# Prefetch distance of the scatter row numbers in the first layer's extra-tile loop on GpSimd

A Trainium2 kernel in raw Bass, reviewed for correctness before it was run.

## The reference

~~~python
import numpy as np
import jax
import jax.numpy as jnp
def _softmax(x, axis=-1):
    return jax.nn.softmax(x, axis=axis)
def _gelu(x):
    return jax.nn.gelu(x, approximate=True)
def _silu(x):
    return jax.nn.silu(x)
def _sigmoid(x):
    return jax.nn.sigmoid(x)
def _layernorm(x, axis=-1, eps=1e-05):
    m = jnp.mean(x, axis=axis, keepdims=True)
    v = jnp.var(x, axis=axis, keepdims=True)
    return (x - m) / jnp.sqrt(v + eps)
def _scatter_add(tgt, idx, src, axis=0):
    return tgt.at[idx].add(src)
def _segment_sum(src, seg, n):
    return jax.ops.segment_sum(src, seg, n)
kernel_name = 'mk_adaln_ffn_d2_seqx_r8_19e266'
def setup_inputs(seed: int=0):
    np.random.seed(seed)
    _w = jnp.asarray
    def _rec_inputs():
        import jax
        import jax.numpy as jnp
        _rk = jax.random.key(seed)
        x = 7.22e-05 + 1 * jax.random.normal(jax.random.fold_in(_rk, 1), (16, 128, 128), jnp.float32)
        _lenS = 128 - jax.random.randint(jax.random.fold_in(_rk, 7), (16,), 0, max(1, 128 // 4) + 1, jnp.int32)
        _lenS2 = 128 - jax.random.randint(jax.random.fold_in(_rk, 8), (16,), 0, max(1, 128 // 4) + 1, jnp.int32)
        fside_BxSxS_0 = 4.13588e-05 + 0.999923 * jax.random.normal(jax.random.fold_in(_rk, 11), (16, 128, 128), jnp.float32)
        itok_B_18_1004 = jax.random.randint(jax.random.fold_in(_rk, 12), (16,), 18, 1005, jnp.int32)
        itok_B_0_2 = jax.random.randint(jax.random.fold_in(_rk, 13), (16,), 0, 3, jnp.int32)
        return (x, fside_BxSxS_0, itok_B_18_1004, itok_B_0_2)
    x, fside_BxSxS_0, itok_B_18_1004, itok_B_0_2 = _rec_inputs()
    def _L0_cond_setup():
        import jax, jax.numpy as jnp
        import numpy as np
        B, L1, L2, DIN, DOUT, H = (8, 128, 128, 128, 128, 16)
        DH = DOUT // H
        SCALE = 1.0 / np.sqrt(DH).astype(np.float32)
        key = jax.random.key(seed)
        ks = jax.random.split(key, 13)
        s = 0.02
        return {'seq1': jax.random.normal(ks[0], (B, L1, DIN), jnp.float32), 'seq2': jax.random.normal(ks[1], (B, L2, DIN), jnp.float32), 'seq_len1': jax.random.randint(ks[2], (B,), 1, L1 + 1, jnp.int32), 'Wq': jax.random.normal(ks[3], (DIN, DOUT), jnp.float32) * s, 'bq': jnp.zeros((DOUT,), jnp.float32), 'Wk': jax.random.normal(ks[4], (DIN, DOUT), jnp.float32) * s, 'bk': jnp.zeros((DOUT,), jnp.float32), 'Wv': jax.random.normal(ks[5], (DIN, DOUT), jnp.float32) * s, 'bv': jnp.zeros((DOUT,), jnp.float32), 'Wo': jax.random.normal(ks[6], (DOUT, DOUT), jnp.float32) * s, 'bo': jnp.zeros((DOUT,), jnp.float32), 'b_prev': jax.random.normal(ks[7], (1, 1, DIN), jnp.float32) * s, 'b_self': jax.random.normal(ks[8], (1, 1, DIN), jnp.float32) * s}
    _L0_cond_all = _L0_cond_setup()
    _L0_cond_in = {k: v for k, v in _L0_cond_all.items() if k in ('Wq', 'bq', 'Wk', 'bk', 'Wv', 'bv', 'Wo', 'bo', 'b_prev', 'b_self')}
    del _L0_cond_all
    def _L0_ffn_setup():
        import jax, jax.numpy as jnp
        import numpy as np
        from jax import lax
        D_MODEL = 128
        D_FF = 512
        NUM_EXPERTS = 24
        TOP_K = 2
        key = jax.random.key(seed)
        ks = jax.random.split(key, 7)
        s1 = 1.0 / np.sqrt(D_MODEL)
        s2 = 1.0 / np.sqrt(D_FF)
        x = jax.random.normal(ks[0], (2, 128, D_MODEL), dtype=jnp.float32)
        gate_w = jax.random.uniform(ks[1], (D_MODEL, NUM_EXPERTS), jnp.float32, -s1, s1)
        gate_b = jax.random.uniform(ks[2], (NUM_EXPERTS,), jnp.float32, -s1, s1)
        w1 = jax.random.uniform(ks[3], (NUM_EXPERTS, D_MODEL, D_FF), jnp.float32, -s1, s1)
        b1 = jax.random.uniform(ks[4], (NUM_EXPERTS, D_FF), jnp.float32, -s1, s1)
        w2 = jax.random.uniform(ks[5], (NUM_EXPERTS, D_FF, D_MODEL), jnp.float32, -s2, s2)
        b2 = jax.random.uniform(ks[6], (NUM_EXPERTS, D_MODEL), jnp.float32, -s2, s2)
        return {'x': x, 'gate_w': gate_w, 'gate_b': gate_b, 'w1': w1, 'b1': b1, 'w2': w2, 'b2': b2}
    _L0_ffn_all = _L0_ffn_setup()
    _L0_ffn_in = {k: v for k, v in _L0_ffn_all.items() if k in ('gate_w', 'gate_b', 'w1', 'b1', 'w2', 'b2')}
    del _L0_ffn_all
    def _L1_cond_setup():
        import jax, jax.numpy as jnp
        import numpy as np
        NEG_INF = -1e+30
        key = jax.random.key(seed)
        k1, k2, k3, k4, k5 = jax.random.split(key, 5)
        B, S, D, A = (16, 128, 128, 32)
        hidden = jax.random.normal(k1, (B, S, D), dtype=jnp.float32)
        W1 = jax.random.normal(k2, (D, A), dtype=jnp.float32) / np.sqrt(D)
        b1 = jax.random.normal(k3, (A,), dtype=jnp.float32) * 0.01
        v = jax.random.normal(k4, (A,), dtype=jnp.float32) / np.sqrt(A)
        prompt_type_ids = jax.random.randint(k5, (B,), 0, 3, dtype=jnp.int32)
        return {'hidden': hidden, 'W1': W1, 'b1': b1, 'v': v, 'prompt_type_ids': prompt_type_ids}
    _L1_cond_all = _L1_cond_setup()
    _L1_cond_in = {k: v for k, v in _L1_cond_all.items() if k in ('W1', 'b1', 'v')}
    del _L1_cond_all
    def _L1_ffn_setup():
        import jax, jax.numpy as jnp
        import numpy as np
        B, S, D = (1, 256, 128)
        E, K, F = (8, 2, 176)
        NS = 2
        SCALE = 2.5
        def _swiglu_mlp(x, wg, wu, wd):
            return jax.nn.silu(x @ wg) * (x @ wu) @ wd
        key = jax.random.key(seed)
        ks = jax.random.split(key, 8)
        s = 0.02
        return {'hidden_states': jax.random.normal(ks[0], (B, S, D), jnp.float32), 'gate_w': jax.random.normal(ks[1], (E, D), jnp.float32) * s, 'w_gate': jax.random.normal(ks[2], (E, D, F), jnp.float32) * s, 'w_up': jax.random.normal(ks[3], (E, D, F), jnp.float32) * s, 'w_down': jax.random.normal(ks[4], (E, F, D), jnp.float32) * s, 'sw_gate': jax.random.normal(ks[5], (D, F * NS), jnp.float32) * s, 'sw_up': jax.random.normal(ks[6], (D, F * NS), jnp.float32) * s, 'sw_down': jax.random.normal(ks[7], (F * NS, D), jnp.float32) * s}
    _L1_ffn_all = _L1_ffn_setup()
    _L1_ffn_in = {k: v for k, v in _L1_ffn_all.items() if k in ('gate_w', 'w_gate', 'w_up', 'w_down', 'sw_gate', 'sw_up', 'sw_down')}
    del _L1_ffn_all
    return {'x': x, 'fside_BxSxS_0': fside_BxSxS_0, 'itok_B_18_1004': itok_B_18_1004, 'itok_B_0_2': itok_B_0_2, 'L0_cond_Wq': _L0_cond_in['Wq'], 'L0_cond_bq': _L0_cond_in['bq'], 'L0_cond_Wk': _L0_cond_in['Wk'], 'L0_cond_bk': _L0_cond_in['bk'], 'L0_cond_Wv': _L0_cond_in['Wv'], 'L0_cond_bv': _L0_cond_in['bv'], 'L0_cond_Wo': _L0_cond_in['Wo'], 'L0_cond_bo': _L0_cond_in['bo'], 'L0_cond_b_prev': _L0_cond_in['b_prev'], 'L0_cond_b_self': _L0_cond_in['b_self'], 'L0_ffn_gate_w': _L0_ffn_in['gate_w'], 'L0_ffn_gate_b': _L0_ffn_in['gate_b'], 'L0_ffn_w1': _L0_ffn_in['w1'], 'L0_ffn_b1': _L0_ffn_in['b1'], 'L0_ffn_w2': _L0_ffn_in['w2'], 'L0_ffn_b2': _L0_ffn_in['b2'], 'L1_cond_W1': _L1_cond_in['W1'], 'L1_cond_b1': _L1_cond_in['b1'], 'L1_cond_v': _L1_cond_in['v'], 'L1_ffn_gate_w': _L1_ffn_in['gate_w'], 'L1_ffn_w_gate': _L1_ffn_in['w_gate'], 'L1_ffn_w_up': _L1_ffn_in['w_up'], 'L1_ffn_w_down': _L1_ffn_in['w_down'], 'L1_ffn_sw_gate': _L1_ffn_in['sw_gate'], 'L1_ffn_sw_up': _L1_ffn_in['sw_up'], 'L1_ffn_sw_down': _L1_ffn_in['sw_down']}
def reference(x, fside_BxSxS_0, itok_B_18_1004, itok_B_0_2, L0_cond_Wq, L0_cond_bq, L0_cond_Wk, L0_cond_bk, L0_cond_Wv, L0_cond_bv, L0_cond_Wo, L0_cond_bo, L0_cond_b_prev, L0_cond_b_self, L0_ffn_gate_w, L0_ffn_gate_b, L0_ffn_w1, L0_ffn_b1, L0_ffn_w2, L0_ffn_b2, L1_cond_W1, L1_cond_b1, L1_cond_v, L1_ffn_gate_w, L1_ffn_w_gate, L1_ffn_w_up, L1_ffn_w_down, L1_ffn_sw_gate, L1_ffn_sw_up, L1_ffn_sw_down):
    import jax
    import jax.numpy as jnp
    def _L0_cond_ref(seq1, seq2, seq_len1, Wq, bq, Wk, bk, Wv, bv, Wo, bo, b_prev, b_self):
        import jax, jax.numpy as jnp
        import numpy as np
        B, L1, L2, DIN, DOUT, H = (8, 128, 128, 128, 128, 16)
        DH = DOUT // H
        SCALE = 1.0 / np.sqrt(DH).astype(np.float32)
        b, l1, _ = seq1.shape
        l2 = seq2.shape[1]
        query = seq2 + b_self
        key = jnp.concatenate([seq1 + b_prev, seq2 + b_self], 1)
        value = jnp.concatenate([seq1, seq2], 1)
        q = (query @ Wq + bq).reshape(b, l2, H, DH).transpose(0, 2, 1, 3)
        k = (key @ Wk + bk).reshape(b, l1 + l2, H, DH).transpose(0, 2, 1, 3)
        v = (value @ Wv + bv).reshape(b, l1 + l2, H, DH).transpose(0, 2, 1, 3)
        score_prev = jnp.einsum('bhqd,bhkd->bhqk', q, k[:, :, :l1]) * SCALE
        score_self = (q * k[:, :, l1:]).sum(-1, keepdims=True) * SCALE
        mask = jnp.arange(l1)[None, :] < seq_len1[:, None]
        score_prev = jnp.where(mask[:, None, None, :], score_prev, -jnp.inf)
        score = jnp.concatenate([score_prev, score_self], -1)
        weights = jax.nn.softmax(score, axis=-1)
        attn = jnp.einsum('bhqk,bhkd->bhqd', weights[..., :-1], v[:, :, :l1])
        attn = attn + weights[..., -1:] * v[:, :, l1:]
        attn = attn.transpose(0, 2, 1, 3).reshape(b, l2, H * DH)
        return attn @ Wo + bo
    def _L0_ffn_ref(x, gate_w, gate_b, w1, b1, w2, b2):
        import jax, jax.numpy as jnp
        import numpy as np
        from jax import lax
        D_MODEL = 128
        D_FF = 512
        NUM_EXPERTS = 24
        TOP_K = 2
        gate_scores = jnp.einsum('bsd,de->bse', x, gate_w) + gate_b
        topk_val, topk_idx = lax.top_k(gate_scores, TOP_K)
        sparse_gates = jax.nn.softmax(topk_val, axis=-1)
        combine = jnp.sum(jax.nn.one_hot(topk_idx, NUM_EXPERTS, dtype=x.dtype) * sparse_gates[..., None], axis=-2)
        h = jax.nn.gelu(jnp.einsum('bsd,edf->besf', x, w1) + b1[None, :, None, :], approximate=False)
        y = jnp.einsum('besf,efd->besd', h, w2) + b2[None, :, None, :]
        out = jnp.einsum('bse,besd->bsd', combine, y)
        return out + x
    def _L1_cond_ref(hidden, W1, b1, v, prompt_type_ids):
        import jax, jax.numpy as jnp
        import numpy as np
        NEG_INF = -1e+30
        B, S, D = hidden.shape
        attn_in = jnp.tanh(jnp.einsum('bsd,da->bsa', hidden, W1) + b1)
        scores = jnp.einsum('bsa,a->bs', attn_in, v)
        idx = jnp.arange(S)
        j = idx[:, None]
        l = idx[None, :]
        prefix_m = l <= j
        postfix_m = l >= j
        cloze_m = l != j
        pt = prompt_type_ids[:, None, None]
        mask = jnp.where(pt == 0, prefix_m[None], jnp.where(pt == 1, postfix_m[None], cloze_m[None]))
        masked_scores = jnp.where(mask, scores[:, None, :], NEG_INF)
        p = jax.nn.softmax(masked_scores, axis=-1)
        cnt = jnp.sum(mask, axis=-1).astype(hidden.dtype)
        pooled = jnp.einsum('bjl,bld->bjd', p, hidden) / cnt[..., None]
        return pooled
    def _L1_ffn_ref(hidden_states, gate_w, w_gate, w_up, w_down, sw_gate, sw_up, sw_down):
        import jax, jax.numpy as jnp
        import numpy as np
        B, S, D = (1, 256, 128)
        E, K, F = (8, 2, 176)
        NS = 2
        SCALE = 2.5
        def _swiglu_mlp(x, wg, wu, wd):
            return jax.nn.silu(x @ wg) * (x @ wu) @ wd
        identity = hidden_states
        x = hidden_states.reshape(-1, hidden_states.shape[-1])
        T = x.shape[0]
        logits = x.astype(jnp.float32) @ gate_w.astype(jnp.float32).T
        scores = jax.nn.softmax(logits, axis=-1)
        topk_w, topk_i = jax.lax.top_k(scores, K)
        topk_w = topk_w / (topk_w.sum(-1, keepdims=True) + 1e-20) * SCALE
        combine = jnp.zeros((T, E), jnp.float32).at[jnp.arange(T)[:, None], topk_i].set(topk_w)
        g = jax.nn.silu(jnp.einsum('td,edf->etf', x, w_gate)) * jnp.einsum('td,edf->etf', x, w_up)
        expert_out = jnp.einsum('etf,efd->etd', g, w_down)
        y = jnp.einsum('te,etd->td', combine, expert_out).astype(x.dtype)
        y = y.reshape(identity.shape)
        return y + _swiglu_mlp(identity, sw_gate, sw_up, sw_down)
    x = x + _L0_ffn_ref(_L0_cond_ref(x, fside_BxSxS_0, itok_B_18_1004, L0_cond_Wq, L0_cond_bq, L0_cond_Wk, L0_cond_bk, L0_cond_Wv, L0_cond_bv, L0_cond_Wo, L0_cond_bo, L0_cond_b_prev, L0_cond_b_self), L0_ffn_gate_w, L0_ffn_gate_b, L0_ffn_w1, L0_ffn_b1, L0_ffn_w2, L0_ffn_b2)
    x = x + _L1_ffn_ref(_L1_cond_ref(x, L1_cond_W1, L1_cond_b1, L1_cond_v, itok_B_0_2), L1_ffn_gate_w, L1_ffn_w_gate, L1_ffn_w_up, L1_ffn_w_down, L1_ffn_sw_gate, L1_ffn_sw_up, L1_ffn_sw_down)
    return x
_drawn_inputs = setup_inputs
def setup_inputs(seed=0):
    import zlib
    import numpy as np
    out = dict(_drawn_inputs(seed))
    spreads = {'L0_cond_bq': (0.0, 0.8),
     'L0_cond_bk': (0.0, 2.0),
     'L0_cond_bv': (0.0, 0.1),
     'L0_cond_bo': (0.0, 0.1)}
    factors = {'fside_BxSxS_0': 8.0,
     'L0_cond_Wq': 8.0,
     'L0_cond_Wk': 8.0,
     'L0_cond_Wv': 6.225,
     'L0_cond_b_prev': 8.0,
     'L0_cond_b_self': 8.0,
     'L0_ffn_gate_b': 3.371,
     'L0_ffn_w1': 4.445,
     'L0_ffn_b1': 5.646,
     'L0_ffn_w2': 3.397,
     'L0_ffn_b2': 8.826,
     'L1_cond_W1': 8.0,
     'L1_cond_b1': 200.0,
     'L1_cond_v': 8.0,
     'L1_ffn_gate_w': 8.0,
     'L1_ffn_w_gate': 8.0,
     'L1_ffn_w_up': 8.0,
     'L1_ffn_w_down': 8.0,
     'L1_ffn_sw_gate': 8.0,
     'L1_ffn_sw_up': 8.0,
     'L1_ffn_sw_down': 8.0}
    for name, (base, spread) in spreads.items():
        noise = np.random.default_rng([zlib.crc32(name.encode()), seed]).standard_normal(out[name].shape)
        drawn = base * np.exp(spread * noise) if base else spread * noise
        out[name] = jnp.asarray(drawn.astype(out[name].dtype))
    for name, factor in factors.items():
        out[name] = (out[name] * factor).astype(out[name].dtype)
    return out
~~~

## The kernel before

This version passed the check below.

Parts that the change does not touch are left out, as marked.

~~~python
from contextlib import ExitStack
import concourse.bass as bass
from concourse import mybir
ALU = mybir.AluOpType
ACT = mybir.ActivationFunctionType
AX_X = mybir.AxisListType.X
F32 = mybir.dt.float32
BF16 = mybir.dt.bfloat16
I32 = mybir.dt.int32
U32 = mybir.dt.uint32
P = 128
B = 16
H = 16
DH = P // H
NG, NJ = 4, 4
SCALE = float(DH) ** -0.5
BIG = 1.0e30
E0, F0 = 24, 512
C0 = F0 // P
RUNS = B + 1
REGION = RUNS * P
RING = 4
TABLE_TILE = 5
RUNS0 = 32
REGION0 = RUNS0 * P
EARLY = 12
DROP = float(2 ** 16)
EXTRA_MIN = B * 2 - E0
EXTRA_MAX = B * 2
EXTRA = EXTRA_MAX + 1
YROWS = B * P * 2 + 1
E1, F1 = 8, 176
FS = 2 * F1
FR = F1 - P
NSH = [(0, 128), (128, 128), (256, 96)]
NS1 = len(NSH)
RW = P + 2
TILES1 = B * P * 2 // P + E1
RING1 = 8
LEVELS1 = 2 * B // 2
WORDS1 = (TILES1 + 2) // 3
FILL_TILES = 14
FILLS = 10
XS_TILES = FILLS * FILL_TILES
YS1 = B * P * 2
A1 = 32
ROUTE_SCALE = 2.5
BLK = 4
NB = B // BLK
W = BLK * P
def attention_moe_kernel(nc, a, out, xs0_dram, ys_dram, xs1_dram, ys1_dram):
    ctx = ExitStack()
    with ctx:
        def sb(name, shape, dt=F32):
            return ctx.enter_context(nc.sbuf_tensor(name, shape, dt))
        def bank(name):
            return ctx.enter_context(nc.psum_tensor(name, [P, 512], F32))
        def sem(name):
            return ctx.enter_context(nc.semaphore(name))
        banks = [bank(f"bank{i}") for i in range(8)]
        ident = sb("ident", [P, P])
        identb = sb("identb", [P, P], BF16)
        before = sb("before", [P, P], BF16)
        onesb = sb("onesb", [P, P], BF16)
        ind = sb("ind", [P, H])
        ind_order = sb("ind_order", [P, H])
        headmask = sb("headmask", [P, NJ])
        iota_e = sb("iota_e", [P, E0])
        iota_p = sb("iota_p", [P, 1])
        iota_k = sb("iota_k", [P, P])
        region_of = sb("region_of", [P, E0])
        ints = sb("ints", [P, 2 * B], I32)
        lens_i, types_i = ints[:, 0:B], ints[:, B:2 * B]
        lens = sb("lens", [P, B])
        haslen = sb("haslen", [P, B])
        keymask = sb("keymask", [P, B])
        types = sb("types", [P, B])
        is_pre = sb("is_pre", [P, B])
        is_post = sb("is_post", [P, B])
        is_cloze = sb("is_cloze", [P, B])
        count = sb("count", [P, B])
# ... lines 82 to 129 left out
        ws = [sb(f"ws{i}", [P, H]) for i in range(2)]
        ps = [sb(f"ps{i}", [P, NJ, P]) for i in range(2)]
        pT = [sb(f"pT{i}", [P, NJ * P]) for i in range(2)]
        den, rec = sb("den", [P, H]), sb("rec", [P, H])
        t1, t2 = sb("t1", [P, P]), sb("t2", [P, P])
        att = [sb(f"att{i}", [P, P]) for i in range(2)]
        attT = [sb(f"attT{i}", [P, P]) for i in range(2)]
        rows_all = sb("rows_all", [P, 2, B, RW])
        rows = [rows_all[:, k, :, :] for k in range(2)]
        lg = sb("lg", [P, E0])
        top8 = sb("top8", [P, 8])
        topi = sb("topi", [P, 8], U32)
        topf = sb("topf", [P, 2])
        picked = [sb(f"picked{i}", [P, E0], BF16) for i in range(2)]
        onehot = sb("onehot", [P, B, 2, E0])
        gap = sb("gap", [P, B])
        held = sb("held", [P, E0])
        rank = sb("rank", [P, E0])
        rsel = sb("rsel", [P, 2, E0])
        slotf = sb("slotf", [P, B, 2])
        slots = sb("slots", [P, B, 2], U32)
        gelu_warm = sb("gelu_warm", [P, 1])
        g1, g2, eg = sb("g1", [P, B]), sb("g2", [P, B]), sb("eg", [P, B])
        cnt, cnt4 = sb("cnt", [P, E0]), sb("cnt4", [P, E0])
        most4 = sb("most4", [P, 1])
        ntf = sb("ntf", [P, E0])
        nti = sb("nti", [P, E0], I32)
        incl = sb("incl", [P, E0])
        below, under = sb("below", [P, E0]), sb("under", [P, E0])
        ej, tj = sb("ej", [P, 1]), sb("tj", [P, 1])
        table = sb("table", [P, 2])
        pad_level = sb("pad_level", [P, 1])
        pow32 = sb("pow32", [1, RING])
        pow64 = sb("pow64", [1, RING])
        pow2048 = sb("pow2048", [1, 2])
        packed = sb("packed", [1, 2 * EXTRA_MAX])
        wordf = sb("wordf", [1, EXTRA_MAX // RING + EXTRA_MAX // 2])
        round_words = sb("round_words", [1, EXTRA_MAX // RING], I32)
        offset_words = sb("offset_words", [1, EXTRA_MAX // 2], I32)
        cnt_early, full, upto = (sb(n, [P, E0]) for n in ("cnt_early", "full", "upto"))
        turn_e, at_e, sel_e = (sb(n, [P, E0]) for n in ("turn_e", "at_e", "sel_e"))
        first_e, late_e = sb("first_e", [P, 1]), sb("late_e", [P, 1])
        packed_e = sb("packed_e", [1, E0])
        wordf_e = sb("wordf_e", [1, E0 // RING])
        order_words = sb("order_words", [1, E0 // RING], I32)
        of_ej, cj, over = sb("of_ej", [P, E0]), sb("cj", [P, 1]), sb("over", [P, 1])
        spread = sb("spread", [P, P], BF16)
        masks = sb("masks", [P, EXTRA], U32)
        rounds_f = sb("rounds_f", [P, 2])
        rounds = sb("rounds", [P, 2], I32)
        idx = sb("idx", [P, E0 + EXTRA], U32)
        row_r = [sb(f"row_r{r}", [P, 1], U32) for r in range(RING)]
        ring = range(RING)
        xt = [sb(f"xt{r}", [P, RW]) for r in ring]
        w1 = [sb(f"w1_{r}", [P, F0 + C0]) for r in ring]
        w2_all = sb("w2_all", [P, E0, C0 * P])
        xT = [sb(f"xT{i}", [P, P]) for i in range(2)]
        hT = [sb(f"hT{i}", [P, C0, P]) for i in range(2)]
        yb = [sb(f"yb{r}", [P, P]) for r in ring]
        w2_r = [t[:, :, :].rearrange("p j k -> p (j k)") for t in ps] + [t[:, :] for t in pT]
        b2_r = [t[:, :] for t in att + attT]
        y12 = [qexp[0][:, 2 * BLK * i:2 * BLK * (i + 1), :].rearrange("p (b k) d -> p b k d", k=2) for i in range(2)]
        mix1, mix2, ms, pe_ = (qexp[1][:, BLK * i:BLK * (i + 1), :] for i in range(4))
        xr = [sb(f"xr{i}", [P, BLK, P]) for i in range(2)]
        yy = [qexp[i // 2][:, 2 * BLK * (i % 2):2 * BLK * (i % 2 + 1), :].rearrange("p (b k) d -> p b k d", k=2) for i in range(NB)]
        late = w2_all[:, :, :].rearrange("p e f -> p (e f)")
        part = lambda n, m=1: late[:, W * n:W * (n + m)]
        x2 = part(0, 4).rearrange("p (b d) -> p b d", b=B)
        x2T = [part(4), part(23)]
        th = sb("th", [A1, W])
        nm = sb("nm", [P, BLK])
        psum_ = sb("psum_", [P, BLK])
        sc_, rs_ = sb("sc_", [P, BLK]), sb("rs_", [P, BLK])
        pn = part(5).rearrange("p (b d) -> p b d", b=BLK)
        pnT = part(6)
        plT = [part(n) for n in (7, 8, 14, 15)]
        fill = sb("fill", [P, RW])
        l8 = sb("l8", [P, BLK, E1])
        ls10, e10 = (sb(n, [P, BLK, E1 + 2]) for n in ("ls10", "e10"))
        z8 = sb("z8", [P, BLK])
        top1 = sb("top1", [P, BLK, 8])
        topi1 = sb("topi1", [P, BLK, 8], U32)
        topf1 = sb("topf1", [P, BLK, 2])
        oh1 = sb("oh1", [P, BLK, 2, E1])
        pickb = sb("pickb", [P, BLK, E1], BF16)
        held1 = sb("held1", [P, NB + 1, E1])
        region1 = sb("region1", [P, E1])
        rank1 = sb("rank1", [P, BLK, E1])
        rsel1 = sb("rsel1", [P, BLK, 2, E1])
        placef1 = sb("placef1", [P, 2 * BLK])
        places1 = sb("places1", [P, B, 2], U32)
        s8, r8 = sb("s8", [P, BLK]), sb("r8", [P, BLK])
        gs1 = sb("gs1", [P, BLK, 2])
        nti1 = sb("nti1", [P, NB, E1], I32)
        ntf1 = sb("ntf1", [P, NB, E1])
        under_level = sb("under_level", [P, LEVELS1, E1])
        at_level, past1, under1 = (sb(n, [P, LEVELS1]) for n in ("at_level", "past1", "under1"))
        lev1, base1, turn1 = (sb(n, [P, 1]) for n in ("lev1", "base1", "turn1"))
        alive1, prefix1, sel1 = (sb(n, [P, E1]) for n in ("alive1", "prefix1", "sel1"))
        table1 = sb("table1", [P, 2])
        most1 = sb("most1", [P, NB - 1])
# ... lines 231 to 292 left out
        lists_full = sem("lists_full")
        copied = sem("copied")
        xt_in = [sem(f"xt_in{r}") for r in range(RING)]
        order_found = sem("order_found")
# ... lines 297 to 323 left out
        weights_kept = sem("weights_kept")
        y_out = [sem(f"y_out{r}") for r in ring]
        y12_in = [sem(f"y12_in{i}") for i in range(2)]
        xr_in = [sem(f"xr_in{i}") for i in range(2)]
# ... lines 328 to 344 left out
        e_done = sem("e_done")
        picks1_ready = sem("picks1_ready")
        rank1_in_ps = sem("rank1_in_ps")
        places_ready = sem("places_ready")
        gates1_ready = sem("gates1_ready")
        gu_in_ps = sem("gu_in_ps")
        silu_done = sem("silu_done")
        hsh_ready = sem("hsh_ready")
        out_acc = sem("out_acc")
        shared_in = sem("shared_in")
        filled = sem("filled")
        ht1_zero = sem("ht1_zero")
        rows_sent = sem("rows_sent")
        plan1_ready = sem("plan1_ready")
        xt1_in = [sem(f"xt1_in{r}") for r in range(RING1)]
        xT1_in_ps = sem("xT1_in_ps")
        xT1_ready = sem("xT1_ready")
        gu1_in_ps = sem("gu1_in_ps")
        silu1_done = sem("silu1_done")
        ht1_ready = sem("ht1_ready")
        hT1_in_ps = sem("hT1_in_ps")
        hT1_ready = sem("hT1_ready")
        y1_in_ps = sem("y1_in_ps")
        yb1_ready = sem("yb1_ready")
        y1_sent = [sem(f"y1_sent{r}") for r in range(RING1)]
        yy_in = [sem(f"yy_in{k}") for k in range(NB)]
        ob_ready = sem("ob_ready")
        ob_out = sem("ob_out")
        table1_ready = sem("table1_ready")
        table1_in_ps = sem("table1_in_ps")
        bounds1_ready = sem("bounds1_ready")
        psA = banks[0:4]
        psY, psZ, psX, psO = banks[4:8]
        VW = DH + 1
        ps_ks, ps_k = psY[:, 0:P], psY[:, P:2 * P]
        ps_self = psY[:, 2 * P:2 * P + H]
        ps_rank, ps_tot = (psY[:, 2 * P + H + E0 * k:2 * P + H + E0 * (k + 1)] for k in range(2))
        ps_a = psY[:, 2 * P + H + 2 * E0:3 * P + H + 3 * E0]
        ps_order = psY[0:1, 3 * P + H + 3 * E0:3 * P + H + 4 * E0]
        ps_wog, ps_lb = (ps_a[:, E0 * n:E0 * (n + 1)] for n in range(2))
        ps_v1 = psZ[:, 0:H * VW].rearrange("p (h c) -> p h c", c=VW)
        ps_q = psZ[:, H * VW:H * VW + P]
        ps_att = psZ[:, H * VW + P:H * VW + 2 * P]
        ps_vs = [psX[:, n * P:(n + 1) * P] for n in range(2)]
        ps_o = psX[:, 2 * P:4 * P]
        ps_chain, ps_rows = banks[4:6], banks[6:8]
        ps_gate, ps_up = (banks[0], banks[2]), (banks[1], banks[3])
        def place(g, t):
            return 2 * NG * (g // 2) + 2 * t + g % 2
        FIRST_CONSTS = 7
        CONSTS = 17
        ALL_CONSTS = CONSTS + 32
        KEYS_MASKED, HEADS_MASKED = 3, 7
        STEPS = B + 6
        LOADS = 6
        def active(i, lag):
            return 0 <= i - lag < B
        def atleast(eng, s, v):
            if v > 0:
                eng.wait_ge(s, v)
        def carry(eng):
            eng.sem_inc(carried, 1)
        def clamped(value, most):
            return nc.s_assert_within(value, 0, most, skip_runtime_bounds_check_because="the table's entries are clamped to this on the chip")
        def round_word(eng, n):
            return eng.value_load(round_words[0:1, bass.ds(n, 1)], min_val=0, max_val=32 ** RING - 1)
        def of_round(word, r):
            return clamped((word // 32 ** r) % 32, E0 - 1)
        def order_word(eng, n):
            return eng.value_load(order_words[0:1, n:n + 1], min_val=0, max_val=64 ** RING - 1)
        def of_order(word, r):
            return clamped((word // 64 ** r) % 32, E0 - 1)
        block = ctx.enter_context(nc.Block())
        @block.sync
        def _(sp):
            def load(i):
                atleast(sp, mid_in_ps, i - 1)
                sp.dma_start(xfT[i % 2][:, :], a["xfT"][i]).then_inc(s_in[i % 2], 16)
            load(0)
            sp.dma_start(first_w[:, :], a["first_w"]).then_inc(w_att, 16)
            sp.dma_start(ints[:, :], a["ints"]).then_inc(w_att, 16)
            load(1)
            sp.dma_start(wog[:, 0:P], a["L0_cond_Wo"]).then_inc(w_rest, 16)
            sp.dma_start(rest_w[:, :], a["rest_w"]).then_inc(w_rest, 16)
            sp.wait_ge(pool_const, CONSTS)
            xs0_m = xs0_dram.rearrange("(m p) d -> m p d", p=P)
            sp.dma_start(xs0_dram.rearrange("(e m p) d -> m p e d", p=P, m=RUNS0)[0], fill[:, :].unsqueeze(1).broadcast_to([P, E0, RW])).then_inc(firsts_filled, 16)
            for i in range(2, LOADS):
                load(i)
            sp.dma_start(second_w[:, :], a["second_w"]).then_inc(w_l1, 16)
            sp.dma_start(wgu1[:, :, :], a["wgu1"].rearrange("d (e f) -> d e f", e=E1)).then_inc(w_l1, 16)
            sp.dma_start(wda1[:, :, :], a["L1_ffn_w_down"].rearrange("e f d -> f e d")[0:P]).then_inc(w_l1, 16)
            sp.dma_start(wdb1[:, :, :], a["wdb1"].rearrange("f (e d) -> f e d", e=E1)).then_inc(w_l1, 16)
            sp.dma_start(wsd[:, :, :], a["wsd"].rearrange("f (c d) -> f c d", c=NS1)).then_inc(w_l1, 16)
            def keep_w2(e):
                for k in range(e, e + 2):
                    sp.dma_start(w2_all[:, k, :], a["L0_ffn_w2"][k]).then_inc(w2_in, 16)
            for i in range(4, LOADS):
                keep_w2(2 * (i - 4))
            sp.dma_start(b2_all, a["L0_ffn_b2"].unsqueeze(0).broadcast_to([P, E0, P])).then_inc(biases_in, 16)
            sp.wait_ge(pool_const, ALL_CONSTS)
# ... lines 446 to 455 left out
            def load_w1(r, e):
                sp.dma_start(w1[r][:, :], w1_d[bass.ds(e, 1)].rearrange("o d f -> (o d) f")).then_inc(tile_in[r], 16)
            for k in range(2):
                load_xr(k)
# ... lines 460 to 464 left out
            for n in range(E0 // RING):
                if n > 0:
                    word = order_word(sp, n)
                for r in ring:
# ... lines 469 to 472 left out
                    sp.wait_ge(lists_full, late + 1)
                    sp.dma_start(xt[r][:, :], xs0_m[bass.ds(e * RUNS0, 1)].rearrange("o p d -> (o p) d")).then_inc(xt_in[r], 16)
                    if n > 0:
                        sp.wait_ge(gelu_done, C0 * (j - RING + 1))
# ... lines 477 to 481 left out
            with sp.Fori(0, nr) as n:
                experts = round_word(sp, n)
                offsets = [sp.value_load(offset_words[0:1, bass.ds(2 * n + h, 1)], min_val=0, max_val=2048 ** 2 - 1) for h in range(2)]
                for r in ring:
                    j = RING * n + r
                    e = of_round(experts, r)
                    row = clamped((offsets[r // 2] // 2048 ** (r % 2)) % 2048, (B - 1) * P)
                    sp.wait_ge(xT_ready, E0 - RING + 1 + j)
                    sp.dma_start(xt[r][:, :], xs0_dram[bass.ds(e * REGION0 + row, P), :]).then_inc(xt_in[r], 16)
                    sp.wait_ge(gelu_done, C0 * (E0 - RING + 1 + j))
                    load_w1(r, e)
            sp.wait_ge(xT_ready, E0 - RING + 1 + RING * nr)
            sp.dma_start(xt[0][:, :], xs0_m[0]).then_inc(xt_in[0], 16)
            for r in ring:
                sp.wait_ge(y_out[r], whole)
            load_y12(0)
            for r in ring:
                sp.wait_ge(y_out[r], 16 * (E0 // RING) + 16 * nr)
            load_y12(1)
            for k in range(2, NB):
# ... lines 502 to 508 left out
            for j in range(TILES1):
                r, n = j % RING1, j // RING1
                if j % 3 == 0:
                    word = sp.value_load(place1[0:1, j // 3:j // 3 + 1], min_val=0, max_val=256 ** 3 - 1)
                if n > 0:
                    sp.wait_ge(y1_sent[r], 16 * n)
                m = clamped((word // 256 ** (j % 3)) % 256, XS_TILES - 1)
                sp.dma_start(xt1[r][:, :], xs1_j[bass.ds(m, 1)].rearrange("o p d -> (o p) d")).then_inc(xt1_in[r], 16)
            ys1_t = ys1_dram[1:YS1 + 1, :].rearrange("(b t k) d -> t b k d", t=P, k=2)
            def load_results(k):
                sp.dma_start(yy[k], ys1_t[:, BLK * k:BLK * (k + 1), :, :]).then_inc(yy_in[k], 16)
            sp.wait_ge(bounds1_ready, 1)
            for k in range(NB - 1):
                bound = sp.value_load(bounds1[0:1, k:k + 1], min_val=BLK * 2, max_val=TILES1)
                for r in range(RING1):
                    sp.wait_ge(y1_sent[r], (bound + (RING1 - 1 - r)) // RING1 * 16)
                load_results(k)
            for r in range(RING1):
                sp.wait_ge(y1_sent[r], 16 * (TILES1 // RING1))
            load_results(NB - 1)
            for k in range(NB):
                sp.wait_ge(ob_ready, k + 1)
                sp.dma_start(out[BLK * k:BLK * (k + 1)].rearrange("b t d -> t b d"), yy[k][:, :, 0, :]).then_inc(ob_out, 16)
            sp.wait_ge(ob_out, 16 * NB)
        @block.gpsimd
        def _(pool):
            g = nc.gpsimd
            def select(t, op, pattern, base, mult, fill):
                return g.affine_select(out=t, in_=t, compare_op=op, fill=fill, base=base, pattern=pattern,
                                       channel_multiplier=mult)
            steps = [0]
            def done(ins):
                steps[0] += 1
                ins.then_inc(pool_const, 1)
                pool.wait_ge(pool_const, steps[0])
            done(g.memset(ident[:, :], 0.0))
            done(select(ident[:, :], ALU.not_equal, [[-1, P]], 0, 1, 1.0))
            done(g.memset(ind[:, :], SCALE))
            done(select(ind[:, :], ALU.is_ge, [[-DH, H]], 0, 1, 0.0))
            done(select(ind[:, :], ALU.is_ge, [[DH, H]], DH - 1, -1, 0.0))
            done(g.iota(iota_p[:, :], pattern=[[0, 1]], base=0, channel_multiplier=1, allow_small_or_imprecise_dtypes=True))
            done(g.iota(iota_k[:, :], pattern=[[1, P]], base=0, channel_multiplier=0, allow_small_or_imprecise_dtypes=True))
            assert steps[0] == FIRST_CONSTS
            done(g.tensor_copy(identb[:, :], ident[:, :]))
            done(g.memset(onesb[:, :], 1.0))
            done(g.memset(before[:, :], 1.0))
            done(select(before[:, :], ALU.is_gt, [[1, P]], 0, -1, 0.0))
            done(g.iota(iota_e[:, :], pattern=[[1, E0]], base=0, channel_multiplier=0, allow_small_or_imprecise_dtypes=True))
            done(g.iota(region_of[:, :], pattern=[[REGION0, E0]], base=0, channel_multiplier=0, allow_small_or_imprecise_dtypes=True))
            done(g.iota(held[:, :], pattern=[[REGION0, E0]], base=0, channel_multiplier=0, allow_small_or_imprecise_dtypes=True))
            done(g.memset(ones_e[:, :], 1.0))
            done(g.memset(fill[:, :], 0.0))
            done(g.iota(fill[:, P:P + 1].bitcast(U32), pattern=[[0, 1]], base=YS1 + 1, channel_multiplier=1))
            assert steps[0] == CONSTS
            def second_layer_constants(i):
                if i == 0:
                    done(g.memset(prebias[:, :], 0.0))
                    done(select(prebias[:, :], ALU.is_ge, [[-1, P]], 0, 1, -BIG))
                    done(g.memset(postbias[:, :], 0.0))
                    done(select(postbias[:, :], ALU.is_ge, [[1, P]], 0, -1, -BIG))
                    done(g.memset(clozebias[:, :], 0.0))
                    done(select(clozebias[:, :], ALU.not_equal, [[-1, P]], 0, 1, -BIG))
                if i == 1:
                    for k in range(2):
                        done(g.iota(rows[k][:, :, P:P + 1].bitcast(U32), pattern=[[2 * P, B], [0, 1]], base=k + 1, channel_multiplier=2))
                    done(g.memset(rows_all[:, :, :, P + 1:P + 2], 0.0))
                    for t in range(RING):
                        done(g.memset(pow32[0:1, t:t + 1], float(32 ** t)))
                        done(g.memset(pow64[0:1, t:t + 1], float(64 ** t)))
                    done(g.memset(pow2048[0:1, 0:1], 1.0))
                    done(g.memset(pow2048[0:1, 1:2], 2048.0))
                    for t in range(8):
                        done(g.memset(pow8[0:1, t:t + 1], float(8 ** t)))
                    for t in range(3):
                        done(g.memset(pow256[0:1, t:t + 1], float(256 ** t)))
                    done(g.iota(region1[:, :], pattern=[[REGION, E1]], base=0, channel_multiplier=0, allow_small_or_imprecise_dtypes=True))
                    done(g.iota(held1[:, 0, :], pattern=[[REGION, E1]], base=0, channel_multiplier=0, allow_small_or_imprecise_dtypes=True))
                    assert steps[0] == ALL_CONSTS
            def expand(b):
                if b == 0:
                    pool.wait_ge(rows_masked, 1)
                    pool.wait_ge(chain_c, HEADS_MASKED)
                atleast(pool, a_in_ps, 4 * (b - 1))
                if b > 0:
                    pool.wait_ge(kA_ready, b + 1)
                    g.tensor_tensor(kexp[b % 2], kA[:, :].unsqueeze(1).broadcast_to([P, NG // 2, P]),
                                    halfmask[:, :].unsqueeze(2).broadcast_to([P, NG // 2, P]), ALU.mult).then_inc(kexp_ready, 1)
                pool.wait_ge(qb_ready, b + 1)
                g.tensor_tensor(qexp[b % 2][:, 0:NJ, :], qb[:, :].unsqueeze(1).broadcast_to([P, NJ, P]),
                                headmask[:, :].unsqueeze(2).broadcast_to([P, NJ, P]), ALU.mult).then_inc(qexp_pool, 1)
            def send_tokens(b):
                pool.wait_ge(slots_ready, b + 1)
                g.tensor_copy(slots[:, b, :], slotf[:, b, :]).then_inc(slots_cast, 1)
                pool.wait_ge(slots_cast, b + 1)
                pool.wait_ge(a_ready, b + 1)
                if b == 0:
                    pool.wait_ge(firsts_filled, 16)
                for k in range(2):
                    g.indirect_dma_start(xs0_dram, bass.IndirectOffsetOnAxis(ap=slots[:, b, k:k + 1], axis=0),
                                         rows[k][:, b, :], None).then_inc(scattered_early if b < EARLY else scattered_late, 16)
            pool.sem_inc(lists_full, 1)
            for i in range(1, STEPS + 1):
                if active(i, 7):
                    send_tokens(i - 7)
                if active(i, 1):
                    expand(i - 1)
                second_layer_constants(i - 1)
            pool.wait_ge(scattered_late, 32 * (B - EARLY))
            pool.sem_inc(lists_full, 1)
            def add_residual(k):
                pool.wait_ge(xr_in[k % 2], 16 * (k // 2 + 1))
                g.tensor_tensor(xr[k % 2][:, :, :], xr[k % 2][:, :, :], rows[0][:, BLK * k:BLK * (k + 1), 0:P], ALU.add).then_inc(xa_ready, 1)
            def send_results(at, r):
                g.indirect_dma_start(ys_dram, bass.IndirectOffsetOnAxis(ap=at, axis=0), yb[r][:, :], None,
                                     bounds_check=YROWS - 1, oob_is_err=False).then_inc(y_out[r], 16)
            add_residual(0)
            add_residual(1)
            for e in range(E0):
                pool.wait_ge(y_ready, e + 1)
                send_results(idx[:, e:e + 1], e % RING)
            pool.wait_ge(plan_ready, 1)
            nr = pool.value_load(rounds[0:1, 0:1], min_val=EXTRA_MIN // RING, max_val=EXTRA_MAX // RING)
            g.tensor_copy(row_r[0][:, :], idx[:, E0:E0 + 1]).then_inc(copied, 1)
            with pool.Fori(0, nr) as n:
                for r in ring:
                    j = RING * n + r
                    pool.wait_ge(y_ready, E0 + 1 + j)
                    pool.wait_ge(copied, j + 1)
                    carry(pool)
                    send_results(row_r[r][:, 0:1], r)
                    q = (r + 1) % RING
                    pool.wait_ge(y_out[q], 16 * (E0 // RING + n + (r + 1) // RING))
                    g.tensor_copy(row_r[q][:, :], idx[:, bass.ds(j + E0 + 1, 1)]).then_inc(copied, 1)
            def send_rows(k):
                pool.wait_ge(ro_ready, k + 1)
                pool.wait_ge(places_ready, k + 1)
                pool.wait_ge(gates1_ready, k + 1)
                for t in range(BLK):
                    b = BLK * k + t
                    for s in range(2):
                        g.indirect_dma_start(xs1_dram, bass.IndirectOffsetOnAxis(ap=places1[:, b, s:s + 1], axis=0),
                                             rows[s][:, b, :], None).then_inc(rows_sent, 16)
            add_residual(2)
            add_residual(3)
            for k in range(NB):
                send_rows(k)
            for j in range(TILES1):
                r = j % RING1
                pool.wait_ge(yb1_ready, j + 1)
                pool.wait_ge(xt1_in[r], 16 * (j // RING1 + 1))
                g.indirect_dma_start(ys1_dram, bass.IndirectOffsetOnAxis(ap=xt1[r][:, P:P + 1].bitcast(U32), axis=0),
                                     yb1[r][:, :], None, bounds_check=YS1, oob_is_err=False).then_inc(y1_sent[r], 16)
        @block.tensor
        def _(pe):
            pe.wait_ge(w_att, 16 * 2)
            pe.wait_ge(pool_const, FIRST_CONSTS)
            for n, (w, c) in enumerate(((wk, 0), (wk, 1), (wq, 1))):
                mm_ = pe.matmul(psY[:, n:n + 1], w, cols[:, c:c + 1], start=True, stop=True)
            mm_.then_inc(cb_in_ps, 1)
            def scores(b, pair):
                if not 0 <= b < B:
                    return
                if pair == 0:
                    pe.wait_ge(qexp_pool, b + 1)
                    pe.wait_ge(kexp_ready, b + 1)
                atleast(pe, pT_ready, 4 * (b - 1) + (2 * pair + 2))
                for j in range(2):
                    for half in range(2):
                        at = slice(half * (P // 2), (half + 1) * (P // 2))
                        m = pe.matmul(psA[2 * pair + half][:, 2 * P * j:2 * P * (j + 1)], qexp[b % 2][at, 2 * pair + j, :],
                                      kexp[b % 2][at, :, :].rearrange("p g k -> p (g k)"), start=True, stop=True)
                        if j == 1:
                            m.then_inc(a_in_ps, 1)
            def turned_weights(b, g):
                if not 0 <= b < B:
                    return
                pe.wait_ge(exp_done, 4 * b + (g + 1))
                for j in range(NJ):
                    m = pe.transpose(psA[g][:, j * P:(j + 1) * P], ps[g % 2][:, j, :], ident[:, :])
                m.then_inc(pT_in_ps, 1)
            def weighted_values(b, g):
                if not 0 <= b < B:
                    return
# ... lines 692 to 702 left out
            for i in range(1, STEPS):
# ... lines 704 to 741 left out
                if active(i, 6):
                    if i == 6:
                        pe.wait_ge(pool_const, CONSTS)
                    pe.wait_ge(picks_ready, i - 5)
                    pe.matmul(ps_rank, before[:, :], picked[i % 2][:, :], start=True, stop=True)
# ... lines 747 to 799 left out
            def w2_ordered(j):
                e = of_order(words0[j // RING], j % RING)
                return lambda c: w2_all[:, bass.ds(e, 1), c * P:(c + 1) * P].rearrange("p o d -> p (o d)")
            def down_extra(j, r):
                pe.wait_ge(weights_kept, 2 * j + 3)
# ... lines 805 to 973 left out
            def up1(j):
                e = expert(j)
                pe.wait_ge(xT1_ready, j + 1)
                if j >= 2:
                    pe.wait_ge(ht1_ready, j - 1)
                pe.matmul(banks[2 + j % 2][:, 0:2 * F1], xT1[j % 2][:, :], wgu1[:, bass.ds(e, 1), :].rearrange("p o f -> p (o f)"),
                          start=True, stop=True).then_inc(gu1_in_ps, 1)
            def turn_hidden1(j):
# ... lines 982 to 987 left out
            def down1(j):
# ... lines 989 to 992 left out
                y = banks[6 + j % 2][:, 0:P]
                pe.matmul(y, hT1[j % 2][:, 0:P], wda1[:, bass.ds(e, 1), :].rearrange("p o d -> p (o d)"), start=True, stop=False)
                pe.matmul(y, hT1[j % 2][:, P:2 * P], wdb1[:, bass.ds(e, 1), :].rearrange("p o d -> p (o d)"), start=False, stop=True).then_inc(y1_in_ps, 1)
            pe.wait_ge(plan1_ready, 1)
            pe.wait_ge(shared_in, NB)
# ... lines 998 to 1176 left out
        def _(dve):
# ... lines 1178 to 1293 left out
            for i in range(1, STEPS):
# ... lines 1295 to 1360 left out
                if i == 1:
                    dve.wait_ge(pool_const, CONSTS)
            ct = Chain(chain_t, 60)
            ct.start(0)
# ... lines 1365 to 1399 left out
            def take_xT(j, r, n, known):
                dve.wait_ge(xt_in[r], 16 * (n + 1))
                place = xt[r][:, P:P + 1].bitcast(U32)
                if known and j < E0:
                    v.tensor_copy(idx[:, j:j + 1], place)
                elif known:
                    v.tensor_tensor(idx[:, j:j + 1], place, masks[:, j - E0:j - E0 + 1], ALU.bitwise_or)
                else:
                    v.tensor_tensor(idx[:, bass.ds(j, 1)], place, masks[:, bass.ds(j - E0, 1)], ALU.bitwise_or)
                dve.wait_ge(xT_in_ps, j + 1)
                if not known or j >= 2:
                    dve.wait_ge(hid_in_ps, C0 * (j - 1))
                v.tensor_copy(xT[r % 2][:, :], banks[5 - r % 2][:, 0:P]).then_inc(xT_ready, 1)
            def take_y(j, r, n, b2):
                dve.wait_ge(t_in_ps, j + 1)
                atleast(dve, y_out[r], 16 * n)
                v.tensor_tensor(yb[r][:, :], banks[6 + r % 2][:, 0:P], b2, ALU.add).then_inc(y_ready, 1)
            def b2_ordered(j):
                e = of_order(words0[j // RING], j % RING)
                return b2_all[:, bass.ds(e, 1), :].rearrange("p o d -> p (o d)")
            def read_table():
                dve.wait_ge(table_in_ps, 1)
                cc.join()
                ct.add(v.tensor_scalar(masks[:, :], banks[7][:, 2 * P:2 * P + EXTRA], iota_p[:, 0:1], DROP, ALU.is_gt, ALU.mult))
                ct.add(v.tensor_tensor(packed[:, 0:EXTRA_MAX].rearrange("p (n r) -> p n r", r=RING), banks[7][0:1, 0:EXTRA_MAX].rearrange("p (n r) -> p n r", r=RING),
                                       pow32[:, :].unsqueeze(1).broadcast_to([1, EXTRA_MAX // RING, RING]), ALU.mult))
# ... lines 1426 to 1481 left out
            def keep_weights(word, r):
                e = of_round(word, r)
                v.tensor_copy(w2_r[r], w2_all[:, bass.ds(e, 1), :].rearrange("p o f -> p (o f)")).then_inc(weights_kept, 1)
                v.tensor_copy(b2_r[r], b2_all[:, bass.ds(e, 1), :].rearrange("p o d -> p (o d)")).then_inc(weights_kept, 1)
            def extra_y(n, r):
                dve.wait_ge(weights_kept, 2 * (RING * n + r + 2))
# ... lines 1488 to 1712 left out
_INS = ['x', 'xfT', 'first_w', 'ints', 'rest_w', 'second_w', 'wgu1', 'wsd', 'wdb1', 'L0_cond_Wo', 'L0_ffn_w1', 'L0_ffn_w2', 'L0_ffn_b2', 'L1_ffn_w_down']
def kernel(**inputs):
# ... lines 1715 to 1742 left out
    for name in _INS:
        v = _np.ascontiguousarray(laid[name])
        arrays[f"in_{name}_dram"] = v
        aps[name] = nc.dram_tensor(f"in_{name}_dram", v.shape, _mybir.dt.from_np(v.dtype), kind="ExternalInput").ap()
    out = nc.dram_tensor("out_0_dram", (B, P, P), F32, kind="ExternalOutput").ap()
    xs0 = nc.dram_tensor("layer0_rows", (E0 * REGION0, RW), F32, kind="Internal").ap()
    ys = nc.dram_tensor("layer0_outputs", (YROWS, P), F32, kind="Internal").ap()
    xs1 = nc.dram_tensor("layer1_rows", (XS_TILES * P, RW), F32, kind="Internal").ap()
    ys1 = nc.dram_tensor("layer1_outputs", (YS1 + 1, P), F32, kind="Internal").ap()
# ... lines 1752 to 1755 left out
~~~

## The change

In the loop over extra expert tiles, GpSimd copies each tile's row numbers from `idx` into a small ring `row_r` before it issues the indirect scatter. The change runs these copies two tiles ahead instead of one, so that a scatter need not wait for a copy that has only just been issued. Two copies are made before the loop, and the ring slot and its reuse wait move on by one. `idx` gains one column, zeroed with the other constants, so that the furthest read stays in bounds.

~~~diff
--- before.py
+++ after.py
@@ -27,8 +27,9 @@
 DROP = float(2 ** 16)
 EXTRA_MIN = B * 2 - E0
 EXTRA_MAX = B * 2
 EXTRA = EXTRA_MAX + 1
+ROW_NUMBERS = E0 + EXTRA + 1
 YROWS = B * P * 2 + 1
 E1, F1 = 8, 176
 FS = 2 * F1
 FR = F1 - P
@@ -176,9 +177,9 @@
         spread = sb("spread", [P, P], BF16)
         masks = sb("masks", [P, EXTRA], U32)
         rounds_f = sb("rounds_f", [P, 2])
         rounds = sb("rounds", [P, 2], I32)
-        idx = sb("idx", [P, E0 + EXTRA], U32)
+        idx = sb("idx", [P, ROW_NUMBERS], U32)
         row_r = [sb(f"row_r{r}", [P, 1], U32) for r in range(RING)]
         ring = range(RING)
         xt = [sb(f"xt{r}", [P, RW]) for r in ring]
         w1 = [sb(f"w1_{r}", [P, F0 + C0]) for r in ring]
@@ -391,9 +392,9 @@
         ps_gate, ps_up = (banks[0], banks[2]), (banks[1], banks[3])
         def place(g, t):
             return 2 * NG * (g // 2) + 2 * t + g % 2
         FIRST_CONSTS = 7
-        CONSTS = 17
+        CONSTS = 18
         ALL_CONSTS = CONSTS + 32
         KEYS_MASKED, HEADS_MASKED = 3, 7
         STEPS = B + 6
         LOADS = 6
@@ -557,8 +558,9 @@
             done(g.iota(region_of[:, :], pattern=[[REGION0, E0]], base=0, channel_multiplier=0, allow_small_or_imprecise_dtypes=True))
             done(g.iota(held[:, :], pattern=[[REGION0, E0]], base=0, channel_multiplier=0, allow_small_or_imprecise_dtypes=True))
             done(g.memset(ones_e[:, :], 1.0))
             done(g.memset(fill[:, :], 0.0))
+            done(g.memset(idx[:, ROW_NUMBERS - 1:], 0))
             done(g.iota(fill[:, P:P + 1].bitcast(U32), pattern=[[0, 1]], base=YS1 + 1, channel_multiplier=1))
             assert steps[0] == CONSTS
             def second_layer_constants(i):
                 if i == 0:
@@ -627,19 +629,20 @@
                 pool.wait_ge(y_ready, e + 1)
                 send_results(idx[:, e:e + 1], e % RING)
             pool.wait_ge(plan_ready, 1)
             nr = pool.value_load(rounds[0:1, 0:1], min_val=EXTRA_MIN // RING, max_val=EXTRA_MAX // RING)
-            g.tensor_copy(row_r[0][:, :], idx[:, E0:E0 + 1]).then_inc(copied, 1)
+            for r in range(2):
+                g.tensor_copy(row_r[r][:, :], idx[:, E0 + r:E0 + r + 1]).then_inc(copied, 1)
             with pool.Fori(0, nr) as n:
                 for r in ring:
                     j = RING * n + r
                     pool.wait_ge(y_ready, E0 + 1 + j)
                     pool.wait_ge(copied, j + 1)
                     carry(pool)
                     send_results(row_r[r][:, 0:1], r)
-                    q = (r + 1) % RING
-                    pool.wait_ge(y_out[q], 16 * (E0 // RING + n + (r + 1) // RING))
-                    g.tensor_copy(row_r[q][:, :], idx[:, bass.ds(j + E0 + 1, 1)]).then_inc(copied, 1)
+                    q = (r + 2) % RING
+                    pool.wait_ge(y_out[q], 16 * (E0 // RING + n + (r + 2) // RING))
+                    g.tensor_copy(row_r[q][:, :], idx[:, bass.ds(j + E0 + 2, 1)]).then_inc(copied, 1)
             def send_rows(k):
                 pool.wait_ge(ro_ready, k + 1)
                 pool.wait_ge(places_ready, k + 1)
                 pool.wait_ge(gates1_ready, k + 1)
~~~

## The check

The check is the build for the chip, then a run in the instruction-level simulator with its race detector on. The run must end, and the outputs must be finite and agree with the reference within bounds. The ways it can end:

A. it passes
B. a data race: two accesses to the same memory (SBUF, PSUM or DRAM) that nothing orders, a PSUM bank conflict among them
C. a semaphore race: a wait that different increments can meet, or an increment or clear that is not ordered with a wait and can change what the wait sees
D. deadlock or hang: instructions wait on each other for ever, whether the build finds the cycle, the simulator stops, or the run times out
E. NaN or inf turns up in an output or on the way
F. wrong values: finite, but they differ from the reference by more than the check allows
G. a read of memory that was never written or still holds another tile's data, or an access out of bounds
H. the build refuses the kernel: no space, an operand or instruction that the hardware rules do not allow, or a check of the builder such as low-precision accumulation
I. the chip stops the program with an error

## The review, before the run

**1. `idx`: written by VectorE in `take_xT`, read by the GpSimd copy.** This is the riskiest place. In trip j the copy now reads column `j + E0 + 2`, while the last VectorE wait is still `pool.wait_ge(y_ready, E0 + 1 + j)`. The read is ordered only if VectorE runs `take_xT(E0+j+2)` before `take_y(E0+j)`. The prologue likewise needs `take_xT(E0+1)` before `take_y(E0-1)`.

The VectorE loop is not shown, so its order must be inferred.
- `down_extra` waits for `2 * j + 3` and `extra_y` for `2 * (RING * n + r + 2)`. Each is one tile more than tile j's own two copies need. That fits tile E0-1's weights being kept in ring slot 3 first, with loop trip j finishing tile j-1.
- SP loads exactly one tile past the end, into `xt[0]`. `take_xT` therefore runs one tile ahead of the trip, and two ahead of `take_y`.
- `take_xT(j)` waits `hid_in_ps, C0 * (j - 1)`, meaning the hidden matmuls of tile j-2 are done. If `take_y(j-2)` came earlier on VectorE, its `t_in_ps` wait would already imply this. The explicit wait suggests that `take_xT(j)` comes first.

Under that order, column E0+j+2 is written before `y_ready` reaches E0+1+j. If the order inside the trip is the reverse, this is a data race.

**2. `row_r` reuse.** The slot for tile j+2 was last read by the scatter of tile j-2. The wait is `16 * (E0 // RING + n + (r + 2) // RING)`, with E0 // RING = 6.
- r=0: slot 2, 6+n scatters, the last being tile 4n-2.
- r=1: slot 3, 6+n scatters, the last being tile 4n-1.
- r=2: slot 0, 7+n scatters, the last being tile 4n.
- r=3: slot 1, 7+n scatters, the last being tile 4n+1.

Each is exactly tile j-2, already issued, so there is neither an overwrite in flight nor a deadlock. The static scatters read `idx` directly, so the two prologue copies overwrite nothing in use.

**3. `copied`.** The copy for tile k is increment k+1: two in the prologue, then one per trip. The wait for `j + 1` therefore still means that tile j's copy has finished. All increments come from one engine in order. The Trainium skill's "GPSIMD Engine Reference" says consecutive Pool instructions are no barrier between its cores; this wait supplies the ordering before the DMA reads the offsets.

**4. `y_out`.** Tile 1's scatter no longer follows a GpSimd wait on `y_out[1]`. The VectorE `take_y` waits `y_out[r], 16 * n` before the `y_ready` that GpSimd needs, so scatters on one ring semaphore still do not overlap. The final totals that SP waits for are unchanged.

**5. Bounds.** `nr` is at most 8, so j is at most 31 and the largest column is 57. `ROW_NUMBERS` is 24 + 33 + 1 = 58, so it fits. The tensor grows by four bytes per partition.

**6. Never-written columns.** The last trip reads column E0 + 4·nr + 1. VectorE writes up to E0 + 4·nr, and the new memset covers only column 57, which is the case nr = 8. With near-balanced routing there are about 20 extra tiles, so nr is about 5 and column 45 is read unwritten. The copy is U32 to U32, so the NaN fill is just an integer there. The value lands in `row_r[1]`, which is never sent after the loop. This is untidy, and it fails only if the simulator rejects integer reads of unwritten SBUF.

**7. Constants.** The added memset makes 7 + 11 = 18 = `CONSTS`. It sits before the final `fill` iota, so earlier positions do not move. `ALL_CONSTS` still adds 6 + 26 = 32.

**8. Numerics.** The same indices reach the same scatters; nothing else changes.

The place that deserves the least trust is the unseen order of `take_xT` and `extra_y` in the VectorE loop; the unwritten last column comes next.

Chances: A 66%, B 17%, C 2%, D 2%, E 1%, F 2%, G 8%, H 1%, I 1%.

Forecast: A

## The result

The version read memory that it had not written, or went out of bounds.

~~~text
RuntimeError: Attempt to read data for sbuf tensor idx (id: 130) accessed memory that's uninitialized
~~~

## The repair

A later version passed the same check. Against the failing version:

~~~diff
--- before.py
+++ after.py
@@ -553,19 +553,19 @@
             done(g.tensor_copy(identb[:, :], ident[:, :]))
             done(g.memset(onesb[:, :], 1.0))
             done(g.memset(before[:, :], 1.0))
             done(select(before[:, :], ALU.is_gt, [[1, P]], 0, -1, 0.0))
             done(g.iota(iota_e[:, :], pattern=[[1, E0]], base=0, channel_multiplier=0, allow_small_or_imprecise_dtypes=True))
             done(g.iota(region_of[:, :], pattern=[[REGION0, E0]], base=0, channel_multiplier=0, allow_small_or_imprecise_dtypes=True))
             done(g.iota(held[:, :], pattern=[[REGION0, E0]], base=0, channel_multiplier=0, allow_small_or_imprecise_dtypes=True))
             done(g.memset(ones_e[:, :], 1.0))
             done(g.memset(fill[:, :], 0.0))
-            done(g.memset(idx[:, ROW_NUMBERS - 1:], 0))
+            done(g.memset(idx[:, E0:], 0))
             done(g.iota(fill[:, P:P + 1].bitcast(U32), pattern=[[0, 1]], base=YS1 + 1, channel_multiplier=1))
             assert steps[0] == CONSTS
             def second_layer_constants(i):
                 if i == 0:
                     done(g.memset(prebias[:, :], 0.0))
                     done(select(prebias[:, :], ALU.is_ge, [[-1, P]], 0, 1, -BIG))
                     done(g.memset(postbias[:, :], 0.0))
                     done(select(postbias[:, :], ALU.is_ge, [[1, P]], 0, -1, -BIG))
                     done(g.memset(clozebias[:, :], 0.0))
~~~

## Why

**What the message says.** The simulator refused a read of `idx` because the bytes were never written. It names neither the instruction nor the column, so those come from counting.

**The count.** The changed loop keeps GpSimd's copies two tiles ahead:

- The prologue copies columns E0 and E0+1.
- Trip j copies `idx[:, bass.ds(j + E0 + 2, 1)]`, and j runs from 0 to 4·nr − 1.
- The furthest column read is therefore E0 + 4·nr + 1.

The version before read `idx[:, bass.ds(j + E0 + 1, 1)]`, so it stopped at E0 + 4·nr.

**What is written.** VectorE fills `idx` in `take_xT(j, ...)`, which first waits for tile j in `xt[r]`.

- SP loads 24 static tiles, then 4·nr in its loop, then one last tile into `xt[0]`. The last tile that arrives is number E0 + 4·nr.
- Tile E0 + 4·nr + 1 would belong to `xt[1]`, which gets 6 + nr loads. `take_xT` for that tile would wait for 7 + nr of them.
- `masks` also ends there. It has EXTRA = 33 columns, so column `j - E0` goes up to 32, which is 4·8.

So VectorE's last column is E0 + 4·nr. The version before passed, which fits.

**The gap.** The only other write shown is the new `done(g.memset(idx[:, ROW_NUMBERS - 1:], 0))`. ROW_NUMBERS is 24 + 33 + 1 = 58, so this zeroes column 57 alone. Column 57 equals E0 + 4·nr + 1 only when nr is 8. The code allows nr from 2 to 8, since `min_val` is 8 // 4 and `max_val` is 32 // 4.

For any smaller nr, the copy at j = 4·nr − 1 (r = 3, the last trip) reads a column that nobody wrote. With nr = 5, for example, it reads column 45. The extra column was placed for the worst case of a count that is known only at run time.

**Why not an earlier read.** A copy could also have run ahead of VectorE's write to its column. The repaired version rules this out, because it keeps every copy and every wait and passes with the race detector on. An unordered pair would have been a race. A read ordered before the write would have taken the zero from the memset and used it as a scatter row number instead of the tile's own.

**The repair.** One line changes: the memset now covers `idx[:, E0:]`, columns 24 to 57. That includes E0 + 4·nr + 1 for every allowed nr. It is still one instruction and one increment, so `CONSTS` stays 18. VectorE waits `pool_const, CONSTS` at `i == 1`, ahead of `take_xT`, so the zeroing comes before its writes.

The repair leaves the surplus copy in place and gives it defined bytes. This is enough, because the copied value goes to `row_r[1]` and no scatter after the loop uses `row_r`. Skipping the surplus copy in the last round would also remove the read; that was not run.

**Not settled.** The value of nr in the failing run is not printed; under this explanation it is below 8.

## On a chip

Probably only the checker objects: the copy would bring leftover bytes into `row_r[1]`, and no later scatter sends that slot. This rests on the kernel's code; nothing shown runs the failing version on a chip.

## The review in hindsight

The review found the cause in item 6 and chose another letter. It counted that the last trip reads column E0 + 4·nr + 1, that VectorE writes up to E0 + 4·nr and that the memset helps only for nr = 8. It even estimated nr at about 5.

The step that went wrong is "The copy is U32 to U32, so the NaN fill is just an integer there." This assumed that an unwritten read matters only if a NaN spreads, and it set the case aside with "it fails only if the simulator rejects integer reads of unwritten SBUF". That an unused result makes a read permissible was never checked. The tool refused the read itself, although the dtype is an integer and no scatter uses the value.

The diff held a warning. It adds a memset solely to give one never-written column a value, so the same column at a smaller nr deserved the same care. Having counted an unwritten read that happens for every nr below 8, the review should have put G first instead of giving it 8%.

Its larger suspicion, the order of `take_xT` and `take_y`, was inferred from the waits and given 17% for a race. The repaired run, with the same copies and waits, showed no race.

## What to carry to other kernels

When a prefetch distance grows, count the furthest element read in the last trip against the furthest one written, for every trip count that the loop's bounds allow and not only the largest. With a run-time trip count the surplus read moves with the count, so initialising just a pad at the end of the buffer, as here, can leave the smaller counts uncovered. Treat a copy that reads unwritten SBUF as a failure of this check even if the dtype is an integer and the value is never used.
